# A change to a kernel

A Trainium2 kernel in Tile for eight cores. Each change is traced through the code before it is run; then its result is given, and at the end why.

## The inputs

From the reference program:

~~~python
kernel_name = 'mk_adaln_d1_jaxref_r8_2bd802'
~~~

The reference program's inputs, by name, type and shape, before any split over the cores:

~~~text
L0_attn_x: bfloat16 [8, 512, 128]
L0_attn_Wqkv: bfloat16 [384, 128]
L0_attn_bqkv: bfloat16 [384]
L0_attn_Wout: bfloat16 [128, 128]
L0_attn_bout: bfloat16 [128]
L0_attn_gamma: bfloat16 [128]
L0_attn_beta: bfloat16 [128]
L0_ffn_ln1_w: bfloat16 [128]
L0_ffn_ln1_b: bfloat16 [128]
L0_ffn_w_qkv: bfloat16 [128, 384]
L0_ffn_w_proj: bfloat16 [128, 128]
L0_ffn_ln2_w: bfloat16 [128]
L0_ffn_ln2_b: bfloat16 [128]
L0_ffn_gate_w: bfloat16 [128, 8]
L0_ffn_gate_b: bfloat16 [8]
L0_ffn_w1: bfloat16 [8, 128, 512]
L0_ffn_w2: bfloat16 [8, 512, 128]
L0_c: bfloat16 [8, 128]
L0_wmod: bfloat16 [128, 768]
~~~

## The kernel

This version passes the check below.

~~~python
import random
import numpy as np
import concourse.bass as bass
import concourse.tile as tile
from concourse import mybir
F32 = mybir.dt.float32
BF = mybir.dt.bfloat16
FH = mybir.dt.float16
U32 = mybir.dt.uint32
A = mybir.AluOpType
AF = mybir.ActivationFunctionType
PSUM = bass.MemoryType.PSUM
P = 128
NT = 4
H = 16
HE = 8
NE = 8
ROWS_A = ["bq", "bk", "bv", "one", "eps", "eps2"]
ROWS_B = ["ln2w", "ln2b", "gate_b"]
ROWS_C = ["bout", "gamma", "beta"]
RI = {n: i for rows in (ROWS_A, ROWS_B, ROWS_C) for i, n in enumerate(rows)}
NR = len(ROWS_A)
EPS = 1e-4 * 8 ** 0.5
SHIFT = 72.0
DEN_MIN, DEN_MAX = 1e-31, 1e31
TILE_BIAS = 2.0
TICK, TICK0, WARM = 3.4133, 1.6, 3300
FILL, FILL0 = 0.427, 1.0
class PTile:
    def __init__(self, pool, shape, dt):
        self.pool, self.shape, self.dt, self.t = pool, shape, dt, None
    def __getitem__(self, k):
        return self.t[k]
class Sched:
    JOINT = ("exp", "tanh")
    OUT = {"pe": 0.2, "act": 0.19, "dve": 0.14, "pool": 0.09}
    def __init__(self, pools):
        self.pools, self.ops, self.avail, self.tile = pools, [], {}, 0
    def ptile(self, pool, shape, dt=F32):
        return PTile(pool, shape, dt)
    def op(self, eng, dur, fn, r=(), w=(), cols=0, fixed=False):
        self.ops.append(dict(eng=eng, dur=dur, fn=fn, r=list(r), w=list(w), tile=self.tile, i=len(self.ops), cols=cols, fixed=fixed))
    def prepare(self):
        ops = self.ops
        lastw, readers, users = {}, {}, {}
        for o in ops:
            pred = set()
            for k in o["r"]:
                pred.update(lastw.get(k, ()))
                readers.setdefault(k, []).append(o["i"])
            for k in o["w"]:
                if k in self.JOINT:
                    lastw.setdefault(k, []).append(o["i"])
                else:
                    pred.update(lastw.get(k, ()))
                    pred.update(readers.get(k, ()))
                    lastw[k] = [o["i"]]
                    readers[k] = []
            pred.discard(o["i"])
            o["ps"] = set(x for x in o["r"] + o["w"] if isinstance(x, PTile))
            for k in o["ps"]:
                users.setdefault(k, []).append(o["i"])
            o["new"] = [k for k in o["w"] if isinstance(k, PTile) and users[k] == [o["i"]]]
            o["pred"] = pred
            o["t0"] = max([self.avail.get(k, 0.0) for k in o["r"] if isinstance(k, str)] + [0.0])
        self.users = users
        self.succ = [[] for _ in ops]
        for o in ops:
            for p in o["pred"]:
                self.succ[p].append((o["i"], self.OUT[ops[p]["eng"]] if ops[p]["eng"] != o["eng"] or o["eng"] == "dve" else 0.0))
        self.cpl = [0.0] * len(ops)
        for o in reversed(ops):
            i = o["i"]
            self.cpl[i] = o["dur"] + max([self.cpl[j] + lat for j, lat in self.succ[i]] + [0.0])
    def plan(self, extra=None, dm=None):
        ops = self.ops
        prio = [self.cpl[o["i"]] - TILE_BIAS * o["tile"] for o in ops]
        if extra:
            prio = [p + e for p, e in zip(prio, extra)]
        dm = dm or [0] * len(ops)
        npred = [len(o["pred"]) for o in ops]
        rt = [o["t0"] for o in ops]
        ready = {e: [] for e in ("pe", "act", "dve", "pool")}
        for o in ops:
            if not o["pred"]:
                ready[o["eng"]].append(o["i"])
        free = dict.fromkeys(ready, 0.0)
        slots = {p: [0.0] * n for p, (_, n) in self.pools.items()}
        where, start, order = {}, [0.0] * len(ops), []
        left = {k: len(v) for k, v in self.users.items()}
        ticks = {}
        end = 0.0
        def clock(t):
            k = int((t + TICK0) / TICK)
            return 1.0 if ticks.get(k - 1, 0) < WARM else 0.615 if ticks.get(k - 2, 0) >= WARM else 0.5
        def stream(t, dur, cols, fixed=False):
            rem = dur
            while True:
                f = 1.0 if fixed else clock(t)
                k = int((t + TICK0) / TICK)
                can = ((k + 1) * TICK - TICK0 - t) / f
                if can >= rem:
                    ticks[k] = ticks.get(k, 0) + cols * rem / dur
                    return t + rem * f
                ticks[k] = ticks.get(k, 0) + cols * can / dur
                rem -= can
                t = (k + 1) * TICK - TICK0 + 1e-6
        todo = len(ops)
        while todo:
            todo -= 1
            best = None
            for e, lst in ready.items():
                cand = []
                for i in lst:
                    t = rt[i]
                    for k in ops[i]["new"]:
                        av = [x for x in slots[k.pool] if x is not None]
                        t = max(t, min(av)) if av else None
                        if t is None:
                            break
                    if t is not None:
                        cand.append((t, i))
                if not cand:
                    continue
                te = max(free[e], min(cand)[0])
                p, i = max((prio[i], -i) for t, i in cand if t <= te + 0.02)
                key = (te, -p, -i)
                if best is None or key < best:
                    best = key
            if best is None:
                return 1e9, None, None, None
            te, _, i = best
            o = ops[i]
            if o["eng"] == "pe":
                t = max(free["pe"], FILL0)
                while t < te:
                    f = clock(t)
                    n = min(512, int((te - t - 0.02) / (f * FILL) * 512))
                    if n < 96:
                        break
                    order.append(-n)
                    t = stream(t, FILL * n / 512, n)
            for k in o["new"]:
                where[k] = min((x, n) for n, x in enumerate(slots[k.pool]) if x is not None)[1]
                slots[k.pool][where[k]] = None
            start[i] = te
            fin = te + o["dur"]
            if o["eng"] == "pe":
                fin = stream(te, o["dur"] + dm[i] * FILL, o["cols"] + 512 * dm[i], o["fixed"])
            o["rdur"] = fin - te
            end = max(end, fin)
            free[o["eng"]] = fin
            ready[o["eng"]].remove(i)
            order.append(i)
            for k in o["ps"]:
                left[k] -= 1
                if left[k] == 0:
                    slots[k.pool][where[k]] = fin + 0.1
            for j, lat in self.succ[i]:
                npred[j] -= 1
                rt[j] = max(rt[j], fin + lat)
                if npred[j] == 0:
                    ready[ops[j]["eng"]].append(j)
        return end, order, where, start
    def search(self, rounds, seed=1):
        rnd = random.Random(seed)
        n = len(self.ops)
        best, ex, dm = self.plan()[0], [0.0] * n, [0] * n
        padded = [o["i"] for o in self.ops if o["eng"] == "pe"]
        for _ in range(rounds):
            new, nd = list(ex), list(dm)
            kind = rnd.random()
            if kind < 0.3:
                for i in rnd.sample(range(n), 4):
                    new[i] += rnd.gauss(0, 6)
            elif kind < 0.55:
                a = rnd.randrange(n)
                d = rnd.gauss(0, 5)
                for i in range(a, min(n, a + rnd.randrange(2, 40))):
                    new[i] += d
            elif kind < 0.75:
                t, e, d = rnd.randrange(NT), rnd.choice(("pe", "act", "dve", "pool")), rnd.gauss(0, 3)
                for o in self.ops:
                    if o["tile"] == t and o["eng"] == e:
                        new[o["i"]] += d
            else:
                a, v = rnd.randrange(len(padded)), rnd.randrange(3)
                for i in padded[a:a + rnd.randrange(1, 8)]:
                    nd[i] = v
            v = self.plan(new, nd)[0]
            if v <= best:
                best, ex, dm = v, new, nd
        return best, ex, dm
    def run(self, rounds=0):
        self.prepare()
        _, ex, dm = self.search(rounds) if rounds else (0, None, None)
        end, order, where, start = self.plan(ex, dm)
        ops, users = self.ops, self.users
        for i in order:
            if i < 0:
                self.fill(-i)
                continue
            o = ops[i]
            o["start"] = start[i]
            for k in o["new"]:
                k.t = self.pools[k.pool][0].tile(k.shape, k.dt, name=f"{k.pool}{where[k]}")
            if dm and dm[i]:
                for _ in range(dm[i]):
                    self.fill(512)
            o["fn"]()
        self.end = end
    def emit(self):
        n = {p: 0 for p in self.pools}
        for o in self.ops:
            for k in o["w"]:
                if isinstance(k, PTile) and k.t is None:
                    pool, c = self.pools[k.pool]
                    k.t = pool.tile(k.shape, k.dt, name=f"{k.pool}{n[k.pool] % c}")
                    n[k.pool] += 1
            o["fn"]()
def input_shard_spec():
    ax = ("core_a", "core_b", "hbm")
    return {"L0_attn_x": (ax, None, None), "L0_c": (ax, None)}
def _consts():
    ident = np.eye(P, dtype=np.float32)
    causal = np.triu(np.ones((64, 64), np.float32))
    causal = np.concatenate([causal, causal], axis=0)
    m16 = (np.arange(P)[:, None] // HE == np.arange(H)[None, :]).astype(np.float32)
    hm = np.repeat(m16.reshape(P, 4, 4).sum(1), P, axis=1)
    bd = np.repeat(m16, HE + 1, axis=1)
    code = np.concatenate([ident * (e + 1) - 1 for e in range(NE)], axis=1)
    iota8 = np.tile(np.arange(NE, dtype=np.float32), (P, 1))
    sel = np.zeros((NR, NR, P), np.float32)
    for r in range(NR):
        sel[r, r] = 1
    e1 = np.float32(1e-4)
    seq = np.zeros((NR, 2, P), np.float32)
    for k in range(2):
        seq[k, k] = 1
        seq[3, k] = 1
        seq[4, k] = np.float16(e1)
        seq[5, k] = e1 - np.float32(np.float16(e1))
    ones2 = np.zeros((NR, P), np.float32)
    ones2[0] = 1
    f = lambda *t: np.concatenate(t, axis=1).astype(np.float16)
    return f(ident), f(sel.reshape(NR, -1), ones2, seq.reshape(NR, -1)), f(causal, hm, bd), f(iota8, code)
def kernel(tc, ins, outs):
    nc = tc.nc
    out = outs[0]
    I = {k[3:]: v for k, v in ins.items()}
    x, c = I["attn_x"], I["c"]
    tabs = [nc.inline_tensor(t, name=n) for t, n in zip(_consts(), ("t_id", "t_sel", "t_mask", "t_code"))]
    from contextlib import ExitStack
    with ExitStack() as st:
        cp = st.enter_context(tc.tile_pool(name="cp", bufs=1))
        wk = st.enter_context(tc.tile_pool(name="wk", bufs=NT))
        sp = st.enter_context(tc.tile_pool(name="sp", bufs=1, space=PSUM))
        mp = st.enter_context(tc.tile_pool(name="mp", bufs=1, space=PSUM))
        sch = Sched({"m": (mp, 3), "s": (sp, 2)})
        fb = st.enter_context(tc.tile_pool(name="fb", bufs=1, space=PSUM)).tile([P, 512], F32, name="fb")
        op, ptile = sch.op, sch.ptile
        def load(shape, dt, name, src, eng=nc.sync):
            t = cp.tile(shape, dt, name=name)
            eng.dma_start(out=t[:], in_=src)
            return t
        def row(v, r=1):
            return v[:].rearrange("(r d) -> r d", r=r)
        def col(v):
            return v.rearrange("(p o) -> p o", o=1)
        veca = cp.tile([len(ROWS_A), P], BF, name="veca")
        vecc = cp.tile([len(ROWS_C), P], BF, name="vecc")
        nc.gpsimd.memset(veca[:], 1.0)
        vecb = cp.tile([len(ROWS_B), P], BF, name="vecb")
        nc.gpsimd.memset(vecb[:], 0.0)
        xt = load([P, NT, P], BF, "xt", x[0].rearrange("(t p) d -> p t d", p=P))
        ccol = load([P, 1], BF, "ccol", col(c[0]), nc.scalar)
        wmod = load([P, 6 * P], BF, "wmod", I["wmod"][:], nc.scalar)
        ident_t = load([P, P], FH, "ident", tabs[0][:])
        wq_n = load([P, 3, P], BF, "wq_n", I["attn_Wqkv"].rearrange("(j p) d -> p j d", p=P))
        nc.sync.dma_start(out=veca[0:3, :], in_=row(I["attn_bqkv"], 3))
        sel_t = load([NR, NR * P + P + 2 * P], FH, "sel_t", tabs[1][:])
        nc.sync.dma_start(out=vecc[0:1, :], in_=row(I["attn_bout"]))
        nc.sync.dma_start(out=vecc[1:2, :], in_=row(I["attn_gamma"]))
        nc.sync.dma_start(out=vecc[2:3, :], in_=row(I["attn_beta"]))
        wo_n = load([P, P], BF, "wo_n", I["attn_Wout"][:])
        masks = load([P, P * 4 + 64 + 144], FH, "masks", tabs[2][:])
        lncol = cp.tile([P, 2], BF, name="lncol")
        nc.sync.dma_start(out=lncol[:, 0:1], in_=col(I["ffn_ln1_w"]))
        nc.sync.dma_start(out=lncol[:, 1:2], in_=col(I["ffn_ln1_b"]))
        w2qkv = load([P, 3 * P], BF, "w2qkv", I["ffn_w_qkv"][:])
        wproj = load([P, P], BF, "wproj", I["ffn_w_proj"][:])
        nc.sync.dma_start(out=vecb[0:1, :], in_=row(I["ffn_ln2_w"]))
        nc.sync.dma_start(out=vecb[1:2, :], in_=row(I["ffn_ln2_b"]))
        nc.sync.dma_start(out=vecb[2:3, 0:NE], in_=row(I["ffn_gate_b"]))
        gw = load([P, NE], BF, "gw", I["ffn_gate_w"][:])
        codes = load([P, NE + NE * P], FH, "codes", tabs[3][:])
        w1 = load([P, NE, 512], BF, "w1", I["ffn_w1"].rearrange("e d h -> d e h"))
        w2 = cp.tile([P, 4, NE, P], BF, name="w2")
        for cc_ in range(4):
            nc.sync.dma_start(out=w2[:, cc_], in_=I["ffn_w2"][:, cc_ * P:(cc_ + 1) * P, :].rearrange("e p d -> p e d"))
        sch.avail.update({"xt": 2.9, "ccol": 3.3, "wmod": 4.5, "ident": 3.4, "wq_n": 4.3, "veca": 5.2, "sel": 5.6, "vecc": 6.6,
                          "wo_n": 7.0, "masks": 7.6, "lncol": 8.5, "w2qkv": 9.0, "wproj": 9.5, "vecb": 11.0, "codes": 12.0,
                          "w1": 16.0, "w2": 20.0})
        onesp = cp.tile([P, P], FH, name="onesp")
        nc.gpsimd.memset(onesp[:], 1.0)
        ident = ident_t[:]
        def sel(r, n=P):
            k = next(len(rows) for rows in (ROWS_A, ROWS_B, ROWS_C) if r in rows)
            return sel_t[0:k, RI[r] * P:RI[r] * P + n]
        seq = sel_t[:, NR * P + P:]
        causal = masks[:, 0:64]
        hmd = masks[:, 64:64 + 512].rearrange("p (j t) -> p j t", j=4)
        bd = masks[:, 576:576 + 144]
        iota8 = codes[:, 0:NE]
        code = codes[:, NE:NE + NE * P]
        nhalf = cp.tile([P, 4], F32, name="nhalf")
        nc.gpsimd.memset(nhalf[:], -0.5)
        wz = cp.tile([P, 512], BF, name="wz")
        nc.vector.memset(wz[:], 0.0)
        sch.fill = lambda n: T.matmul(fb[:, 0:n], wz[:, 0:P], wz[:, 0:n], start=True, stop=True)
        V, G, S, T = nc.vector, nc.gpsimd, nc.scalar, nc.tensor
        th = cp.tile([P, 1], F32, name="th")
        sc = cp.tile([P, 1], FH, name="sc")
        wT = cp.tile([P, 3, P], BF, name="wT")
        mods = cp.tile([P, 2], F32, name="mods")
        scb = cp.tile([P, P], FH, name="scb")
        lncf = cp.tile([P, 2], F32, name="lncf")
        mb = cp.tile([P, 4, P], F32, name="mb")
        gg = cp.tile([P, 2, P], F32, name="gg")
        sg = cp.tile([P, 2, P], F32, name="sg")
        gam = cp.tile([P, P], F32, name="gam")
        gbe = cp.tile([P, P], F32, name="gbe")
        cb1 = cp.tile([P, P], F32, name="cb1")
        xb = cp.tile([P, NT, P], F32, name="xb")
        va = cp.tile([P, 3, P], F32, name="va")
        vb = cp.tile([P, 2, P], F32, name="vb")
        wof = cp.tile([P, P], F32, name="wof")
        wo2 = cp.tile([P, 2, P], FH, name="wo2")
        wsum = cp.tile([P, 2], F32, name="wsum")
        bof = cp.tile([1, P], F32, name="bof")
        bsum = cp.tile([1, 2], F32, name="bsum")
        bo2 = cp.tile([1, 2, P], FH, name="bo2")
        def setup():
            op("act", 0.1, lambda: S.activation(th[:], ccol[:], AF.Tanh, scale=0.5), ["ccol"], ["th"])
            op("dve", 0.07, lambda: V.scalar_tensor_tensor(out=sc[:], in0=th[:], scalar=1.0, in1=ccol[:], op0=A.add, op1=A.mult), ["th", "ccol"], ["sc"])
            wp = ptile("m", [P, 3, P])
            def f():
                for j in range(3):
                    T.matmul(wp[:, j, :], wq_n[:, j, :], ident, start=(j == 0), stop=(j == 2))
            op("pe", 0.6, f, ["wq_n", "ident"], [wp])
            op("act", 0.37, lambda: S.copy(wT[:], wp[:]), [wp], ["wT"])
            mo_ = ptile("m", [P, 2])
            def f():
                for j in range(2):
                    T.matmul(mo_[:, j:j + 1], wmod[:, j * P:(j + 1) * P], sc[:], start=(j == 0), stop=(j == 1))
            op("pe", 0.2, f, ["wmod", "sc"], [mo_])
            def f():
                V.tensor_scalar(out=mods[:, 0:1], in0=mo_[:, 0:1], scalar1=0.5, scalar2=None, op0=A.mult)
                V.tensor_scalar(out=mods[:, 1:2], in0=mo_[:, 1:2], scalar1=0.5, scalar2=1.0, op0=A.mult, op1=A.add)
            op("dve", 0.13, f, [mo_], ["mods"])
            op("pool", 0.23, lambda: G.tensor_copy(out=scb[:], in_=sc[:, 0:1].to_broadcast([P, P])), ["sc"], ["scb"])
            mbp = ptile("m", [P, 4, P])
            op("pe", 0.53, lambda: T.matmul(mbp[:], scb[:], wmod[:, 2 * P:6 * P], start=True, stop=True), ["scb", "wmod"], [mbp])
            op("act", 0.48, lambda: S.activation(mb[:], mbp[:], AF.Copy, scale=0.5), [mbp], ["mb"])
            def clamp(k, src):
                nm = f"g{k}"
                op("pool", 0.6, lambda: G.tensor_scalar(out=sg[:, k, :], in0=src, scalar1=0.0, scalar2=2.0, op0=A.is_ge, op1=A.mult), ["mb"], ["s" + nm])
                op("pool", 0.26, lambda: G.tensor_scalar(out=sg[:, k, :], in0=sg[:, k, :], scalar1=-1.0, scalar2=1.0, op0=A.add, op1=A.mult), ["s" + nm], ["s" + nm])
                op("pool", 0.4, lambda: G.tensor_tensor(out=gg[:, k, :], in0=sg[:, k, :], in1=src, op=A.mult), ["s" + nm, "mb"], [nm])
                op("pool", 0.49, lambda: G.tensor_scalar(out=gg[:, k, :], in0=gg[:, k, :], scalar1=0.25, scalar2=None, op0=A.max), [nm], [nm])
                op("pool", 0.4, lambda: G.tensor_tensor(out=gg[:, k, :], in0=sg[:, k, :], in1=gg[:, k, :], op=A.mult), ["s" + nm, nm], [nm])
            clamp(0, mb[:, 0, :])
            vap = ptile("m", [P, 3, P])
            def f():
                for k, r in enumerate(("gamma", "beta", "bout")):
                    T.matmul(vap[:, k, :], sel(r), vecc[:], start=(k == 0), stop=(k == 2))
            op("pe", 0.6, f, ["vecc", "sel"], [vap])
            op("act", 0.37, lambda: S.copy(va[:], vap[:]), [vap], ["va"])
            op("pool", 0.41, lambda: G.tensor_tensor(out=gam[:], in0=gg[:, 0, :], in1=va[:, 0, :], op=A.mult), ["g0", "va"], ["gam"])
            wop = ptile("m", [P, P])
            op("pe", 0.22, lambda: T.matmul(wop[:], wo_n[:], ident, start=True, stop=True), ["wo_n", "ident"], [wop])
            def f():
                V.tensor_reduce(out=wsum[:, 0:1], in_=wop[:], axis=mybir.AxisListType.X, op=A.add)
                V.tensor_reduce(out=bsum[:, 0:1], in_=va[0:1, 2, :], axis=mybir.AxisListType.X, op=A.add)
                V.tensor_scalar(out=wsum[:, 1:2], in0=wsum[:, 0:1], scalar1=1.0 / P, scalar2=None, op0=A.mult)
                V.tensor_scalar(out=bsum[:, 1:2], in0=bsum[:, 0:1], scalar1=1.0 / P, scalar2=None, op0=A.mult)
                V.tensor_scalar(out=wof[:], in0=wop[:], scalar1=wsum[:, 1:2], scalar2=None, op0=A.subtract)
                V.tensor_scalar(out=bof[:], in0=va[0:1, 2, :], scalar1=bsum[:, 1:2], scalar2=None, op0=A.subtract)
            op("dve", 1.05, f, [wop, "va"], ["wof"])
            op("pool", 0.23, lambda: G.tensor_copy(out=wo2[:, 0, :], in_=wof[:]), ["wof"], ["wo2"])
            op("pool", 0.41, lambda: G.tensor_tensor(out=wo2[:, 1, :], in0=wof[:], in1=gam[:], op=A.mult), ["wof", "gam"], ["wo2"])
            op("pool", 0.23, lambda: G.tensor_copy(out=bo2[:, 0, :], in_=bof[:]), ["wof"], ["wo2"])
            op("pool", 0.41, lambda: G.tensor_tensor(out=bo2[:, 1, :], in0=bof[:], in1=gam[0:1, :], op=A.mult), ["wof", "gam"], ["wo2"])
            op("pool", 0.41, lambda: G.tensor_tensor(out=gbe[:], in0=gg[:, 0, :], in1=va[:, 1, :], op=A.mult), ["g0", "va"], ["gbe"])
            for i in range(NT):
                op("pool", 0.38, lambda i=i: G.tensor_tensor(out=xb[:, i, :], in0=xt[:, i, :], in1=gbe[:], op=A.add), ["xt", "gbe"], [f"xb{i}"])
                if i == 0:
                    op("pool", 0.26, lambda: G.tensor_scalar(out=cb1[:], in0=mb[:, 2, :], scalar1=1.0, scalar2=1.0, op0=A.add, op1=A.mult), ["mb"], ["cb1"])
                    op("pool", 0.13, lambda: G.tensor_copy(out=lncf[:], in_=lncol[:]), ["lncol"], ["lncf"])
            vbp = ptile("m", [P, 2, P])
            def f():
                for k, r in enumerate(("ln2w", "ln2b")):
                    T.matmul(vbp[:, k, :], sel(r), vecb[:], start=(k == 0), stop=(k == 1))
            op("pe", 0.4, f, ["vecb", "sel"], [vbp])
            op("act", 0.27, lambda: S.copy(vb[:], vbp[:]), [vbp], ["vb"])
            clamp(1, mb[:, 3, :])
        def rstd(tag, src_keys, stat, scale=None, eps=1e-5, sch=sch):
            op = sch.op
            ve = wk.tile([P, 1], F32, name="ve" + tag)
            rs = wk.tile([P, 1], F32, name="rs" + tag)
            if scale is None:
                op("pool", 0.175, lambda: G.tensor_scalar(out=ve[:], in0=stat, scalar1=eps, scalar2=None, op0=A.add), src_keys, [ve.name])
            else:
                op("pool", 0.175, lambda: G.tensor_scalar(out=ve[:], in0=stat, scalar1=scale, scalar2=eps, op0=A.mult, op1=A.add), src_keys, [ve.name])
            op("pool", 0.505, lambda: G.tensor_tensor(out=rs[:], in0=ve[:], in1=nhalf[:, 0:1], op=A.pow), [ve.name], [rs.name])
            return rs[:], rs.name
        def ln_stats(tag, keys, src, sch=sch):
            op = sch.op
            s6 = wk.tile([P, 6], F32, name="s6" + tag)
            mv = wk.tile([P, 2], F32, name="mv" + tag)
            op("dve", 0.2, lambda: V.bn_stats(out=s6[:], in_=src()), keys, [s6.name])
            op("dve", 0.075, lambda: V.bn_aggr(out=mv[:], in_=s6[:]), [s6.name], [mv.name])
            rs, rk = rstd(tag, [mv.name], mv[:, 1:2], sch=sch)
            return mv[:, 0:1], mv.name, rs, rk
        hT = cp.tile([P, NT, P], FH, name="hT")
        qk = cp.tile([P, NT, 2, P], FH, name="qk")
        vones = cp.tile([P, NT, H, 9], FH, name="vones")
        nc.gpsimd.memset(vones[:, :, :, 8:9], 1.0)
        v2 = cp.tile([P, NT, H, 9], FH, name="v2")
        nc.gpsimd.memset(v2[:, :, :, 8:9], 1.0)
        ktok = cp.tile([P, NT, P], FH, name="ktok")
        x1 = cp.tile([P, NT, P], F32, name="x1")
        h2h = cp.tile([P, NT, P], FH, name="h2h")
        q2 = cp.tile([P, NT, P], FH, name="q2")
        k2m = cp.tile([P, NT, 4, P], FH, name="k2m")
        kr = cp.tile([P, 2], F32, name="kr")
        pt = cp.tile([P, NT, NT, H, P], BF, name="pt")
        fin = cp.tile([P, NT, P], BF, name="fin")
        every = cp.tile([P, NT, 8, P], BF, name="every")
        def stage_a(i):
            sch.tile = i
            n = str(i)
            mu, mk, rs, rk = ln_stats("x", ["xt"], lambda: xt[:, i, :])
            xh = wk.tile([P, P], FH, name="xh")
            op("dve", 0.223, lambda: V.tensor_scalar(out=xh[:], in0=xt[:, i, :], scalar1=mu, scalar2=rs, op0=A.subtract, op1=A.mult), ["xt", mk, rk], ["xh" + n])
            xT = ptile("m", [P, P], FH)
            op("pe", 0.15, lambda: T.transpose(xT[:], xh[:], ident), ["xh" + n, "ident"], [xT], cols=128)
            op("act", 0.344, lambda: S.activation(hT[:, i, :], xT[:], AF.Identity, scale=mods[:, 1:2], bias=mods[:, 0:1]), [xT, "mods"], ["hT" + n])
            qkp = ptile("m", [P, 3, P])
            def f():
                T.matmul(qkp[:, 0:2, :], veca[:], seq, start=True, stop=False)
                T.matmul(qkp[:, 2, :], sel("bv"), veca[:], start=False, stop=False)
            op("pe", 0.37, f, ["veca", "sel", "xh" + n], [qkp], cols=18)
            def f():
                for j in range(2):
                    T.matmul(qkp[:, j, :], wT[:, j, :], hT[:, i, :], start=False, stop=False)
                T.matmul(qkp[:, 2, :], hT[:, i, :], wT[:, 2, :], start=False, stop=True)
            op("pe", 0.4, f, ["wT", "hT" + n], [qkp], cols=384)
            ee = wk.tile([P, 2, P], F32, name="ee")
            op("act", 0.264, lambda: S.activation(ee[:], qkp[:, 0:2, :], AF.Exp, bias=-1.0001), [qkp], ["ee" + n])
            op("act", 0.158, lambda: S.copy(vones[:, i, :, 0:8], qkp[:, 2, :].rearrange("p (h f) -> p h f", h=H)), [qkp], ["vones" + n])
            op("dve", 0.2, lambda: V.tensor_scalar(out=ee[:], in0=ee[:], scalar1=1.0, scalar2=1e-4, op0=A.min, op1=A.add), ["ee" + n], ["ee" + n])
            op("dve", 0.331, lambda: V.tensor_tensor(out=qk[:, i], in0=ee[:], in1=qkp[:, 0:2, :], op=A.max), ["ee" + n, qkp], ["qk" + n])
            km = wk.tile([P, 4, P], FH, name="km")
            op("dve", 0.335, lambda: V.tensor_tensor(out=km[:], in0=qk[:, i, 1, None, :].to_broadcast([P, 4, P]), in1=hmd, op=A.mult), ["qk" + n, "masks"], ["km" + n])
            kT = ptile("m", [P, P], FH)
            op("pe", 0.15, lambda: T.transpose(kT[:], qk[:, i, 1, :], ident), ["qk" + n], [kT], cols=128)
            op("act", 0.158, lambda: S.copy(ktok[:, i, :], kT[:]), [kT], ["ktok" + n])
            am = wk.tile([P, 4, 4, 64], BF, name="am", bufs=3)
            for half in range(2):
                sps = ptile("s", [P, 2, 8, 64])
                def f(half=half, sps=sps):
                    for s in range(2):
                        for j in range(4):
                            for g2 in range(2):
                                g = 2 * half + g2
                                T.matmul(sps[64 * s:64 * s + 64, g2, j, :], km[32 * g:32 * g + 32, j, 64 * s:64 * s + 64],
                                         qk[32 * g:32 * g + 32, i, 0, 64 * s:64 * s + 64], start=True, stop=True)
                op("pe", 0.3, f, ["km" + n, "qk" + n], [sps], cols=256)
                op("dve", 0.602, lambda half=half, sps=sps: V.tensor_tensor(
                    out=am[:, 2 * half:2 * half + 2], in0=sps[:, :, 0:4, :],
                    in1=causal[:, None, None, :].to_broadcast([P, 2, 4, 64]), op=A.mult), [sps, "masks"], [f"am{n}{half}"])
            ss = [1] if i == 0 else [0, 1]
            kv = ptile("m", [P, 2, 144])
            def f():
                for t in range(i):
                    T.matmul(kv[:], ktok[:, t, :], vones[:, t].rearrange("p h f -> p (h f)")[:, None, :].to_broadcast([P, 2, 144]), start=(t == 0), stop=False)
                T.matmul(kv[:, 1, :], ktok[0:64, i, :], vones[0:64, i].rearrange("p h f -> p (h f)"), start=(i == 0), stop=True)
            op("pe", 0.23 + 0.3 * i, f, [f"ktok{t}" for t in range(i + 1)] + [f"vones{t}" for t in range(i + 1)], [kv])
            kvs = wk.tile([P, 2, 144], BF, name="kvs")
            op("dve", 0.369 if i else 0.22, lambda: V.tensor_tensor(out=kvs[:, ss[0]:2, :], in0=kv[:, ss[0]:2, :], in1=bd[:, None, :].to_broadcast([P, len(ss), 144]), op=A.mult),
               [kv, "masks"], ["kvs" + n])
            av = ptile("m", [P, H, 9])
            for half in range(2):
                def f(half=half):
                    avf = av[:].rearrange("p h f -> p (h f)")
                    if half == 0:
                        for s in ss:
                            T.matmul(avf[64 * s:64 * s + 64], qk[:, i, 0, 64 * s:64 * s + 64], kvs[:, s, :], start=True, stop=False)
                    for s in range(2):
                        r = slice(64 * s, 64 * s + 64)
                        for h in range(8 * half, 8 * half + 8):
                            T.matmul(av[r, h, :], am[r, h // 4, h % 4, :], vones[r, i, h, :], start=(half == 0 and h == 0 and s not in ss), stop=(h == H - 1))
                op("pe", (0.75 if i else 0.6) if half == 0 else 0.43, f, [f"am{n}{half}", "vones" + n, "qk" + n, "kvs" + n, "sel"], [av])
            den = wk.tile([P, H], F32, name="dena")
            ao = wk.tile([P, H, HE], FH, name="aoa")
            op("dve", 0.08, lambda: V.tensor_scalar(out=den[:], in0=av[:, :, 8], scalar1=EPS, scalar2=None, op0=A.add), [av], ["dena" + n])
            op("dve", 0.165, lambda: V.reciprocal(out=den[:], in_=den[:]), ["dena" + n], ["dena" + n])
            op("dve", 0.202, lambda: V.tensor_tensor(out=ao[:], in0=av[:, :, 0:8], in1=den[:, :, None].to_broadcast([P, H, HE]), op=A.mult), [av, "dena" + n], ["aoa" + n])
            aTp = ptile("m", [P, P], FH)
            aT = wk.tile([P, P], FH, name="aTa")
            op("pe", 0.15, lambda: T.transpose(aTp[:], ao[:].rearrange("p h f -> p (h f)"), ident), ["aoa" + n], [aTp], cols=128)
            op("act", 0.158, lambda: S.copy(aT[:], aTp[:]), [aTp], ["aTa" + n])
            ops_ = ptile("m", [P, 2, P])
            def f():
                T.matmul(ops_[:], sel_t[0:1, NR * P:NR * P + P], bo2[:], start=True, stop=False)
                T.matmul(ops_[:], aT[:], wo2[:], start=False, stop=True)
            op("pe", 0.62, f, ["aTa" + n, "wo2", "sel"], [ops_], cols=256)
            jk = wk.tile([P, P], FH, name="jk")
            ssq = wk.tile([P, 1], F32, name="ssq")
            op("act", 0.251, lambda: S.activation(jk[:], ops_[:, 0, :], AF.Square, accum_out=ssq[:]), [ops_], ["ssq" + n])
            rs1, rk1 = rstd("o", ["ssq" + n], ssq[:], scale=1.0 / P)
            op("dve", 0.263, lambda: V.scalar_tensor_tensor(out=x1[:, i, :], in0=ops_[:, 1, :], scalar=rs1, in1=xb[:, i, :], op0=A.mult, op1=A.add), [ops_, rk1, "xb" + n], ["x1" + n])
            mu2, mk2, rs2, rk2 = ln_stats("1", ["x1" + n], lambda: x1[:, i, :])
            t2 = wk.tile([P, P], F32, name="t2")
            op("dve", 0.263, lambda: V.scalar_tensor_tensor(out=t2[:], in0=x1[:, i, :], scalar=mu2, in1=cb1[:], op0=A.subtract, op1=A.mult), ["x1" + n, mk2, "cb1"], ["t2" + n])
            op("dve", 0.263, lambda: V.scalar_tensor_tensor(out=h2h[:, i, :], in0=t2[:], scalar=rs2, in1=mb[:, 1, :], op0=A.mult, op1=A.add), ["t2" + n, rk2, "mb"], ["h2h" + n])
            mu3, mk3, rs3, rk3 = ln_stats("2", ["h2h" + n], lambda: h2h[:, i, :])
            hh = wk.tile([P, P], FH, name="hh")
            op("dve", 0.223, lambda: V.tensor_scalar(out=hh[:], in0=h2h[:, i, :], scalar1=mu3, scalar2=rs3, op0=A.subtract, op1=A.mult), ["h2h" + n, mk3, rk3], ["hh" + n])
            hhT = ptile("m", [P, P], FH)
            xnT = wk.tile([P, P], FH, name="xnT")
            op("pe", 0.15, lambda: T.transpose(hhT[:], hh[:], ident), ["hh" + n], [hhT], cols=128)
            op("act", 0.344, lambda: S.activation(xnT[:], hhT[:], AF.Identity, scale=lncf[:, 0:1], bias=lncf[:, 1:2]), [hhT, "lncf"], ["xnT" + n])
            qp = ptile("m", [P, 3, P])
            def f():
                T.matmul(qp[:, 1, :], w2qkv[:, P:2 * P], xnT[:], start=True, stop=False)
                T.matmul(qp[:, 0, :], w2qkv[:, 0:P], xnT[:], start=False, stop=False)
                T.matmul(qp[:, 2, :], xnT[:], w2qkv[:, 2 * P:3 * P], start=False, stop=True)
            op("pe", 0.45, f, ["xnT" + n, "w2qkv"], [qp], cols=384)
            if i == 0:
                ksum = wk.tile([P, 1], F32, name="ksum", bufs=1)
                op("dve", 0.198, lambda: V.tensor_reduce(out=ksum[:], in_=qp[:, 1, :], axis=mybir.AxisListType.X, op=A.add), [qp], ["ksum"])
                op("dve", 0.07, lambda: V.tensor_scalar(out=kr[:, 0:1], in0=ksum[:], scalar1=1.0 / P, scalar2=None, op0=A.mult), ["ksum"], ["kr"])
            kc = wk.tile([P, P], FH, name="kc")
            op("dve", 0.258, lambda: V.tensor_scalar(out=kc[:], in0=qp[:, 1, :], scalar1=kr[:, 0:1], scalar2=None, op0=A.subtract), [qp, "kr"], ["kc" + n])
            op("act", 0.158, lambda: S.copy(q2[:, i, :], qp[:, 0, :]), [qp], ["q2" + n])
            op("dve", 0.335, lambda: V.tensor_tensor(out=k2m[:, i], in0=kc[:, None, :].to_broadcast([P, 4, P]), in1=hmd, op=A.mult), ["kc" + n, "masks"], ["k2m" + n])
            op("act", 0.158, lambda: S.copy(v2[:, i, :, 0:8], qp[:, 2, :].rearrange("p (h f) -> p h f", h=H)), [qp], ["v2" + n])
        def block(kt, qt):
            sch.tile = qt
            for half in range(2):
                sps = ptile("s", [P, 2, 4, P])
                def f(half=half, sps=sps):
                    for j in range(4):
                        for g2 in range(2):
                            g = half * 2 + g2
                            T.matmul(sps[:, g2, j, :], k2m[32 * g:32 * g + 32, kt, j, :], q2[32 * g:32 * g + 32, qt, :], start=True, stop=True)
                op("pe", 0.52, f, [f"k2m{kt}", f"q2{qt}"], [sps], cols=256)
                op("act", 0.904, lambda half=half, sps=sps: S.activation(
                    pt[:, qt, kt, 8 * half:8 * half + 8, :], sps[:].rearrange("p a b q -> p (a b) q"), AF.Exp, bias=-SHIFT, scale=8 ** -0.5),
                    [sps], [f"pt{qt}{kt}{half}", "exp"])
        def stage_b(i, cc, sch, native, redo=False):
            op, ptile = sch.op, sch.ptile
            sch.tile = i
            n = str(i)
            acc = ptile("m", [P, H, 9])
            for part in [range(k, k + 1) for k in range(NT)]:
                def f(part=part):
                    for kt in part:
                        for h in range(H):
                            T.matmul(acc[:, h, :], pt[:, i, kt, h, :], v2[:, kt, h, :], start=(kt == 0 and h == 0), stop=(kt == NT - 1 and h == H - 1))
                op("pe", 0.465 * len(part), f, [f"pt{n}{kt}{hf}" for kt in part for hf in range(2)] + [f"v2{kt}" for kt in part], [acc], cols=144 * len(part), fixed=True)
            den = wk.tile([P, H], F32, name="denb")
            ao = wk.tile([P, H, HE], FH, name="aob")
            op("dve", 0.165, lambda: V.reciprocal(out=den[:], in_=acc[:, :, 8]), [acc], ["denb" + n])
            op("dve", 0.202, lambda: V.tensor_tensor(out=ao[:], in0=acc[:, :, 0:8], in1=den[:, :, None].to_broadcast([P, H, HE]), op=A.mult), [acc, "denb" + n], ["aob" + n])
            if not redo:
                lim = wk.tile([P, H], F32, name="lim")
                op("pool", 0.16, lambda: G.tensor_scalar(out=lim[:], in0=den[:], scalar1=1.0 / DEN_MAX, scalar2=1.0, op0=A.is_ge, op1=A.mult), ["denb" + n], ["lim" + n])
                op("pool", 0.16, lambda: G.tensor_scalar(out=good[:, i, :], in0=den[:], scalar1=1.0 / DEN_MIN, scalar2=1.0, op0=A.is_le, op1=A.mult), ["denb" + n], ["good" + n])
                op("pool", 0.2, lambda: G.tensor_tensor(out=good[:, i, :], in0=good[:, i, :], in1=lim[:], op=A.mult), ["lim" + n, "good" + n], ["good" + n])
            aTp = ptile("m", [P, P], FH)
            aT = wk.tile([P, P], FH, name="aTb")
            op("pe", 0.15, lambda: T.transpose(aTp[:], ao[:].rearrange("p h f -> p (h f)"), ident), ["aob" + n], [aTp], cols=128)
            op("dve", 0.198, lambda: V.tensor_copy(out=aT[:], in_=aTp[:]), [aTp], ["aTb" + n])
            h3 = ptile("m", [P, P])
            def f():
                T.matmul(h3[:], ident, h2h[:, i, :], start=True, stop=False)
                T.matmul(h3[:], aT[:], wproj[:], start=False, stop=True)
            op("pe", 0.38, f, ["h2h" + n, "aTb" + n, "wproj"], [h3], cols=256)
            mu, mk, rs, rk = ln_stats("3", [h3], lambda: h3[:], sch)
            t3 = wk.tile([P, P], F32, name="t3")
            op("dve", 0.263, lambda: V.scalar_tensor_tensor(out=t3[:], in0=h3[:], scalar=mu, in1=vb[:, 0, :], op0=A.subtract, op1=A.mult), [h3, mk, "vb"], ["t3" + n])
            xn = wk.tile([P, P], FH, name="xn")
            op("dve", 0.263, lambda: V.scalar_tensor_tensor(out=xn[:], in0=t3[:], scalar=rs, in1=vb[:, 1, :], op0=A.mult, op1=A.add), ["t3" + n, rk, "vb"], ["xn" + n])
            xTp = ptile("m", [P, P], FH)
            xT = wk.tile([P, P], FH, name="xT3")
            op("pe", 0.15, lambda: T.transpose(xTp[:], xn[:], ident), ["xn" + n], [xTp], cols=128)
            op("dve", 0.198, lambda: V.tensor_copy(out=xT[:], in_=xTp[:]), [xTp], ["xT3" + n])
            lg = ptile("m", [P, NE])
            def f():
                T.matmul(lg[:], sel("gate_b"), vecb[:, 0:NE], start=True, stop=False)
                T.matmul(lg[:], xT[:], gw[:], start=False, stop=True)
            op("pe", 0.25, f, ["xT3" + n, "vecb", "sel"], [lg], cols=8)
            mx = wk.tile([P, 8], F32, name="mx")
            ix = wk.tile([P, 8], U32, name="ix")
            oh = wk.tile([P, NE], F32, name="oh")
            dg = wk.tile([P, NE, P], FH, name="dg")
            xm = wk.tile([P, NE, P], FH, name="xm")
            op("dve", 0.13, lambda: V.max(out=mx[:], in_=lg[:]), [lg], ["mx" + n])
            op("dve", 0.13, lambda: V.max_index(out=ix[:], in_max=mx[:], in_values=lg[:]), [lg, "mx" + n], ["ix" + n])
            op("dve", 0.39, lambda: V.tensor_scalar(out=dg[:].rearrange("p e t -> p (e t)"), in0=code, scalar1=ix[:, 0:1], scalar2=None, op0=A.is_equal), ["ix" + n, "codes"], ["dg" + n])
            for hf in range(2):
                xmp = ptile("m", [P, 4, P])
                op("pe", 0.43, lambda hf=hf, xmp=xmp: T.matmul(xmp[:], xn[:], dg[:, 4 * hf:4 * hf + 4, :], start=True, stop=True), ["xn" + n, "dg" + n], [xmp], cols=512)
                if hf == 0:
                    op("dve", 0.602, lambda xmp=xmp: V.tensor_copy(out=xm[:, 0:4, :], in_=xmp[:]), [xmp], [f"xm{n}0"])
                else:
                    op("act", 0.478, lambda xmp=xmp: S.copy(xm[:, 4:8, :], xmp[:]), [xmp], [f"xm{n}1"])
            op("dve", 0.07, lambda: V.tensor_scalar(out=oh[:], in0=iota8, scalar1=ix[:, 0:1], scalar2=1.0 if native else 0.5, op0=A.is_equal, op1=A.mult), ["ix" + n, "codes"], ["oh" + n])
            hp = ptile("m", [P, 4, P])
            for ch in range(4):
                def f(ch=ch):
                    for e in range(NE):
                        T.matmul(hp[:, ch, :], w1[:, e, ch * P:(ch + 1) * P], xm[:, e, :], start=(ch == 0 and e == 0), stop=(ch == 3 and e == NE - 1))
                op("pe", 0.86, f, [f"xm{n}0", f"xm{n}1", "w1"], [hp], cols=1024)
            g = wk.tile([P, 4, P], BF, name="g")
            if native:
                op("act", 0.478, lambda: S.activation(g[:], hp[:], AF.Gelu_apprx_tanh), [hp, "exp", "tanh"], ["g" + n])
            else:
                sq = wk.tile([P, 4, P], F32, name="sq", bufs=1)
                op("act", 0.478, lambda: S.activation(sq[:], hp[:], AF.Square), [hp], ["sq" + n])
                op("dve", 0.6, lambda: V.scalar_tensor_tensor(out=sq[:], in0=sq[:], scalar=1.0 / 0.044715, in1=hp[:], op0=A.add, op1=A.mult), ["sq" + n, hp], ["sq" + n])
                op("act", 0.52, lambda: S.activation(sq[:], sq[:], AF.Tanh, scale=0.044715 * 0.7978845608028654), ["sq" + n], ["sq" + n, "tanh"])
                op("dve", 0.6, lambda: V.scalar_tensor_tensor(out=g[:], in0=sq[:], scalar=1.0, in1=hp[:], op0=A.add, op1=A.mult), ["sq" + n, hp], ["g" + n])
            ym = wk.tile([P, NE, P], BF, name="ym")
            for hf in range(2):
                yq = ptile("m", [P, 4, P])
                for c2 in range(2):
                    def f(hf=hf, yq=yq, c2=c2):
                        for ch in range(2 * c2, 2 * c2 + 2):
                            T.matmul(yq[:], g[:, ch, :], w2[:, ch, 4 * hf:4 * hf + 4, :], start=(ch == 0), stop=(ch == 3))
                    op("pe", 0.855, f, ["g" + n, "w2"], [yq], cols=1024)
                if hf == 0:
                    op("dve", 0.602, lambda yq=yq: V.tensor_tensor(out=ym[:, 0:4, :], in0=yq[:], in1=oh[:, 0:4, None].to_broadcast([P, 4, P]), op=A.mult), [yq, "oh" + n], [f"ym{n}0"])
                else:
                    op("act", 0.478, lambda yq=yq: S.activation(ym[:, 4:8, :], yq[:], AF.Copy, scale=1.0 if native else 0.5), [yq], [f"ym{n}1"])
            mo = ptile("m", [P, P])
            def f():
                T.matmul(mo[:], aT[:], wproj[:], start=True, stop=False)
                T.matmul(mo[:], ident, h2h[:, i, :], start=False, stop=False)
                for e in range(NE):
                    T.matmul(mo[:], ident if e < 4 else dg[:, e, :], ym[:, e, :], start=False, stop=(e == NE - 1))
            op("pe", 1.07, f, [f"ym{n}0", f"ym{n}1", "dg" + n, "h2h" + n, "aTb" + n, "wproj"], [mo], cols=1280)
            t4 = wk.tile([P, P], F32, name="t4")
            op("dve", 0.2, lambda: V.tensor_tensor(out=t4[:], in0=mo[:], in1=gg[:, 1, :], op=A.mult), [mo, "g1"], ["t4" + n])
            op("dve", 0.2, lambda: V.tensor_tensor(out=fin[:, i, :], in0=t4[:], in1=x1[:, i, :], op=A.add), ["t4" + n, "x1" + n], ["fin" + n])
            if redo:
                return
            def f():
                cc.remote_dma_broadcast_einops(every[:, i], fin[:, i, :], remote_sem=cc.sems[i], repeat="R p f -> S p R f")
                cc.wait_inc(cc.sems[i], 16, acquire=[every[:, i]])
                nc.sync.dma_start(out=out[:, i * P:(i + 1) * P, :].rearrange("r p d -> p r d"), in_=every[:, i])
            op("pool", 1.5, f, ["fin" + n], ["out" + n])
        good = cp.tile([P, NT, H], F32, name="good")
        good1 = cp.tile([P, 1], FH, name="good1")
        good8 = cp.tile([P, 8, 1], FH, name="good8")
        goodi = cp.tile([P, 1], mybir.dt.int32, name="goodi")
        def verdict(cc):
            def f():
                with nc.allow_low_precision(reason="small counts"):
                    V.tensor_reduce(out=good1[:], in_=good[:].rearrange("p t h -> p (t h)"), axis=mybir.AxisListType.X, op=A.add)
            op("dve", 0.15, f, [f"good{i}" for i in range(NT)], ["good1"])
            def f():
                cc.remote_dma_broadcast_einops(good8[:], good1[:], remote_sem=cc.sems[NT], repeat="R p f -> S p R f")
                cc.wait_inc(cc.sems[NT], 16, acquire=[good8[:]])
            op("pool", 0.3, f, ["good1"], ["good8"])
            bp = ptile("m", [P, 8])
            op("pe", 0.2, lambda: T.matmul(bp[:], onesp[:], good8[:].rearrange("p r o -> p (r o)"), start=True, stop=True), ["good8"], [bp])
            op("dve", 0.1, lambda: V.tensor_reduce(out=goodi[:], in_=bp[:], axis=mybir.AxisListType.X, op=A.min), [bp], ["goodi"])
        def exact(i):
            for h in range(H):
                g, j = h // 4, h % 4
                sps = sp.tile([P, 2, 8, 64], F32, name=f"s{h % 2}")
                sv = sps[:, 0].rearrange("p a b -> p (a b)")
                for kt in range(NT):
                    T.matmul(sv[:, kt * P:(kt + 1) * P], q2[32 * g:32 * g + 32, i, :], k2m[32 * g:32 * g + 32, kt, j, :], start=(kt == 0), stop=(kt == NT - 1))
                mx = wk.tile([P, 1], F32, name="rowmax")
                V.tensor_reduce(out=mx[:], in_=sv, axis=mybir.AxisListType.X, op=A.max)
                nm = wk.tile([P, 1], F32, name="rowneg")
                V.tensor_scalar(out=nm[:], in0=mx[:], scalar1=-8 ** -0.5, scalar2=None, op0=A.mult)
                pe_ = wk.tile([P, NT, P], BF, name="prow", bufs=2)
                S.activation(pe_[:].rearrange("p a b -> p (a b)"), sv, AF.Exp, bias=nm[:], scale=8 ** -0.5)
                tp = mp.tile([P, NT, P], F32, name=f"m{h % 2}")
                for kt in range(NT):
                    T.matmul(tp[:, kt, :], pe_[:, kt, :], ident, start=(kt == 0), stop=(kt == NT - 1))
                V.tensor_copy(out=pt[:, i, :, h, :], in_=tp[:])
        with tc.collective(replica_groups=[list(range(8))], shared_outs=[every[:], good8[:]], sems=NT + 2) as cc:
            setup()
            for i in range(NT):
                stage_a(i)
            for n in range(NT):
                for kt, qt in [(k, n) for k in range(n + 1)] + [(n, q) for q in range(n)]:
                    block(kt, qt)
            for i in range(NT):
                stage_b(i, cc, sch, i >= 1)
            verdict(cc)
            with tc.manual_schedule():
                sch.run(2000)
            safe = nc.values_load(goodi[0:1, 0:1], min_val=0, max_val=P * NT * H)
            with tc.If(safe < P * NT * H):
                for i in range(NT):
                    again = Sched(sch.pools)
                    exact(i)
                    stage_b(i, cc, again, False, redo=True)
                    again.emit()
                whole = every[:].rearrange("p t r f -> p (t r f)").rearrange("p (r x) -> p r x", r=8)
                cc.remote_dma_broadcast_einops(whole, fin[:].rearrange("p t f -> p (t f)"), remote_sem=cc.sems[NT + 1], repeat="R p x -> S p R x")
                cc.wait_inc(cc.sems[NT + 1], 16, acquire=[every[:]])
                for i in range(NT):
                    nc.sync.dma_start(out=out[:, i * P:(i + 1) * P, :].rearrange("r p d -> p r d"), in_=whole[:, :, i * P:(i + 1) * P])
~~~

## The check

Each version is built for the chip and then run in the instruction-level simulator with its race detector on. The run must end, and the outputs must be finite and agree with the reference within bounds. A version can fail by a data race, a semaphore race, a deadlock, NaN or inf, wrong values, a read of memory that it has not written, or a refusal by the build. The simulator fills memory that was never written with NaN and refuses most reads of bytes that still belong to an earlier tile. Tile gives a tile its slot at its first write; tiles of one tag take their slots in the order in which the code first writes them, while other ready work may be reordered; a deadlock over slots is found when the kernel is built. The race detector takes semaphore waits and drains, with what follows from them, as order. Queue order serves between TensorE's matmuls and transposes, except in the row-tile case below; on another engine it does not order a compute instruction's write after an earlier compute instruction's read, whatever the distance. It also counts as data races, when nothing orders them, two engines on one PSUM bank and 32-partition quadrant, reads included; two matmuls from different row tiles of one tiling mode into one bank and quadrant; and two Pool instructions in which different Q7 cores both read or both write the same 16 partitions, the cores being counted from each operand's start partition. A wait on an engine's compute instruction covers its earlier compute instructions. Most reads of SBUF or PSUM bytes last written under another tensor's name are refused, padding included.

## Change 1, to the kernel above

~~~diff
--- before.py
+++ after.py
@@ -22,7 +22,7 @@
 NR = len(ROWS_A)
 EPS = 1e-4 * 8 ** 0.5
 SHIFT = 72.0
-DEN_MIN, DEN_MAX = 1e-31, 1e31
+DEN_MIN, DEN_MAX = 1e20, 1e31
 TILE_BIAS = 2.0
 TICK, TICK0, WARM = 3.4133, 1.6, 3300
 FILL, FILL0 = 0.427, 1.0
@@ -707,7 +707,7 @@
                 stage_b(i, cc, sch, i >= 1)
             verdict(cc)
             with tc.manual_schedule():
-                sch.run(2000)
+                sch.run()
             safe = nc.values_load(goodi[0:1, 0:1], min_val=0, max_val=P * NT * H)
             with tc.If(safe < P * NT * H):
                 for i in range(NT):
~~~

### Trace

1. The diff, hunk by hunk.
   - `DEN_MIN` goes from 1e-31 to 1e20. It is read once, in `stage_b`, in the `good` comparison. No buffer, bank, tag or semaphore changes.
   - `sch.run(2000)` becomes `sch.run()`, so `rounds=0`. The random search is skipped, and the order and PSUM slots come from the base plan.

2. What the new threshold decides. `den` holds the reciprocal of the softmax sum. `good` gets `scalar1=1.0 / DEN_MIN`, `op0=A.is_le`, so it is 1 only for den ≤ 1e-20, that is, a sum of at least 1e20. The exponent is `scale*score - 72`, so a row would need a scaled score near 118. Layer-normalised inputs should not give that in every row and head, so `good` is about 0 everywhere. 1e-20 is a normal float32 immediate and `lim` is unchanged.

3. Which branch runs. `good1` sums 64 flags, is broadcast, `onesp` sums over 128 partitions, and `goodi` is the minimum over eight ranks. With zeros, `safe` is 0, inside `min_val=0`, and `0 < 8192` takes the If. All cores reduce the same eight columns, so all branch alike. The fallback, idle before, now decides the output.

4. Does `run()` work without search? `self.search(rounds) if rounds else (0, None, None)` gives ex=None and dm=None. `plan` turns dm into zeros, and `if dm and dm[i]` guards the later use. The danger is `return 1e9, None, None, None`, if three "m" slots are held by ops that wait for a fourth. In early setup, `wp` is ready at 4.3 and `mo_` at 4.5; xh0 comes at about 4.7, so `mo_` goes before the xT tiles. Later, acc0 to acc2 could hold slots while tile 3 still needs one. Tile 3 has priority by its long remaining path, but a full simulation of the plan is not feasible here. This stays a small risk.

5. `exact(i)`, head 0. g=0, j=0: four matmuls with K=32, M=128, N=128 fill `sv`, 512 fp32 = one bank, start only at kt=0, one row tile. Head 5: g=1, j=1, tile `s1`. Head 15: g=3, j=3, `s1`; its previous user was head 13, whose Exp must have released it. Row tiles change between tiles, not inside one.

6. Values. `nm` is -max·8^-0.5 and Exp uses the same scale, so the row maximum becomes 1 and sums are at least 1. `tp[:, kt, :]` is pe_ᵀ, [key, query], and goes to `pt[:, i, :, h, :]`, the layout that `stage_b` reads. The centring by `kr` removes one constant per query, which softmax ignores. No division by zero follows.

7. `again.emit()` slots: acc m0, aTp m1, h3 m2, xTp m0, lg m1, xmp m2 and m0, hp m1, yq m2 and m0, mo m1. Each earlier holder's last read precedes the reuse in program order: `t3` reads h3 before xmp, `ix` reads lg before hp, `g` reads hp before mo. native=False pairs the 0.5 in `oh` and in `ym` with the (tanh+1)·h form.

8. Final broadcast. `whole` splits 4·8·128 = 4096 elements into 8·512; `fin` gives 512 per rank. Output slice i is [128, 8, 128], matching `out`. Semaphore `cc.sems[5]` exists, as sems=NT+2=6, and has one use with 16.

9. Can a peer's second write land in `every` while this core's first output DMA still reads it, or before another core's first broadcast has landed? The verdict depends on `den`, not on those DMAs, so it does not order them. On each core, Tile orders the local rewrite of `fin` after its send, and `acquire=[every[:]]` covers the later reads. With the verdict ruled out, any cross-core order here is left to the collective's ready signals. Whether these are sent per broadcast or only at entry is not in the printed lines, and the Trainium skill does not say.

10. Does the `out` rewrite follow the first stores? Both are tracked DMAs on the sync queue over the same DRAM bytes; Tile emits the wait that the skill's DMA page requires between dependent DMAs.

11. Weighing. The change forces a complete recomputation whose values trace out correct. The riskiest access is the second remote write into `every`, left to the collective's handshake; next is the unsearched plan. If either fails, the race is the likelier outcome. The forecast is a pass, with moderate confidence.

Verdict before the run: it passes the check (chance of passing: 64 in 100).

### Result

The version failed with a data race.

~~~text
concourse.bass_interp.WorkerRaceCondition: Worker process crashed during simulation: 1 (exit code 1), 2 (exit code 1), 3 (exit code 1), 4 (exit code 1), 5 (exit code 1), 6 (exit code 1), 8 (exit code 1)
Worker 1 raised bass_rust.RaceCondition: Multi-core race on every_197: prior op issued by core 2, current op issued by core 6 (detected on core 0)
WRITE(every_197) without proper synchronization with prior op WRITE(every_197) that updates collective_3_88 to 2, but this WRITE only waited on collective_3_88 >= 0.
Prior Instruction I-1998 :  PL RemoteDMABroadcastHostgenTriggerAnt wait:S[DVE_88]>=168 out=[dt.bfloat16@every_197_set+3072:[[4096, 128], [1, 1024]]] in=[dt.bfloat16@fin_196_set+384:[[512, 128], [1, 128]]] contiguous_bytes=256 remote_sem=104 remote_sem_name=collective_3_88 local_sem_update=SyncUpdate(sync_type='semaphore', id=120, ant_name='DMAHOSTGEN1_88', update_mode='sem-add-imm', update_value=16, update_reg=None) src_stride_d=0 src_stride_i=262144 src_stride_j=0 dst_stride_s=256 dst_stride_i=262144 dst_stride_j=0 dim_i=128 dim_j=1 dst_shared=False cce=0 cce_dtype=0 replica_group_size=8 port [cut]
Current Instruction I-3809 :  PL RemoteDMABroadcastHostgenTriggerAnt out=[dt.bfloat16@every_197_set:[[4096, 128], [1, 4096]]] in=[dt.bfloat16@fin_196_set:[[512, 128], [1, 512]]] contiguous_bytes=1024 remote_sem=106 remote_sem_name=collective_5_88 local_sem_update=SyncUpdate(sync_type='semaphore', id=121, ant_name='DMAHOSTGEN2_88', update_mode='sem-add-imm', update_value=16, update_reg=None) src_stride_d=0 src_stride_i=262144 src_stride_j=0 dst_stride_s=1024 dst_stride_i=262144 dst_stride_j=0 dim_i=128 dim_j=1 dst_shared=False cce=0 cce_dtype=0 replica_group_size=8 port_peer_only=False  layer=t [cut]
Prior Instruction Traceback:
File "kernel.py", line 710, in kernel
sch.run()
File "kernel.py", line 210, in run
o["fn"]()
File "kernel.py", line 662, in f
cc.remote_dma_broadcast_einops(every[:, i], fin[:, i, :], remote_sem
~~~

## Trying a fix

Step 9 located this. `I-1998` is core 2's tile 3 send (`every` offset 3072, `collective_3_88` to 2); `I-3809` is core 6's rewrite (`collective_5_88`), which waited only for count 0. Both reach core 0. The repair gives the fallback its own destination, because `verdict` acknowledges no arrival in `every`.

~~~diff
--- before.py
+++ after.py
@@ -430,5 +430,5 @@
         nc.gpsimd.memset(v2[:, :, :, 8:9], 1.0)
         ktok = cp.tile([P, NT, P], FH, name="ktok")
-        x1 = cp.tile([P, NT, P], F32, name="x1")
+        x1 = xb
         h2h = cp.tile([P, NT, P], FH, name="h2h")
         q2 = cp.tile([P, NT, P], FH, name="q2")
@@ -438,4 +438,5 @@
         fin = cp.tile([P, NT, P], BF, name="fin")
         every = cp.tile([P, NT, 8, P], BF, name="every")
+        whole = cp.tile([P, 8, NT * P], BF, name="whole")
         def stage_a(i):
             sch.tile = i
@@ -691,5 +692,5 @@
                 nm = wk.tile([P, 1], F32, name="rowneg")
                 V.tensor_scalar(out=nm[:], in0=mx[:], scalar1=-8 ** -0.5, scalar2=None, op0=A.mult)
-                pe_ = wk.tile([P, NT, P], BF, name="prow", bufs=2)
+                pe_ = wk.tile([P, NT, P], BF, name="prow", bufs=1)
                 S.activation(pe_[:].rearrange("p a b -> p (a b)"), sv, AF.Exp, bias=nm[:], scale=8 ** -0.5)
                 tp = mp.tile([P, NT, P], F32, name=f"m{h % 2}")
@@ -697,5 +698,5 @@
                     T.matmul(tp[:, kt, :], pe_[:, kt, :], ident, start=(kt == 0), stop=(kt == NT - 1))
                 V.tensor_copy(out=pt[:, i, :, h, :], in_=tp[:])
-        with tc.collective(replica_groups=[list(range(8))], shared_outs=[every[:], good8[:]], sems=NT + 2) as cc:
+        with tc.collective(replica_groups=[list(range(8))], shared_outs=[every[:], good8[:], whole[:]], sems=NT + 2) as cc:
             setup()
             for i in range(NT):
@@ -716,7 +717,6 @@
                     stage_b(i, cc, again, False, redo=True)
                     again.emit()
-                whole = every[:].rearrange("p t r f -> p (t r f)").rearrange("p (r x) -> p r x", r=8)
-                cc.remote_dma_broadcast_einops(whole, fin[:].rearrange("p t f -> p (t f)"), remote_sem=cc.sems[NT + 1], repeat="R p x -> S p R x")
-                cc.wait_inc(cc.sems[NT + 1], 16, acquire=[every[:]])
+                cc.remote_dma_broadcast_einops(whole[:], fin[:].rearrange("p t f -> p (t f)"), remote_sem=cc.sems[NT + 1], repeat="R p x -> S p R x")
+                cc.wait_inc(cc.sems[NT + 1], 16, acquire=[whole[:]])
                 for i in range(NT):
                     nc.sync.dma_start(out=out[:, i * P:(i + 1) * P, :].rearrange("r p d -> p r d"), in_=whole[:, :, i * P:(i + 1) * P])
~~~

No first-pass send or output DMA touches `whole`, so the fallback send has nothing there to race with. It costs 8192 bytes per partition; updating `xb` in place as `x1` returns 2048 and one `prow` slot 1024. A hand count leaves about 4.5 KiB of roughly 208 KiB. Open risks are that count, a shared tile first used inside the If, and fallback values not yet compared. A pass is more likely than not. Chance of passing: 74 in 100.

The patched version passed the check.

The run confirms that a separate destination removes the race, that the build accepts the space and that the fallback's values agree; the patched version was not run on a chip. The patch cures the fault and keeps both changed lines. It gives up 8 KiB per partition and, between neighbouring heads in `exact`, the overlap that two `prow` slots allowed. No run tested `x1 = xb` or `bufs=1` alone, so the need for either is unproven.

## Why change 1 failed

The rule comes from how the collective's calls behave: as called here, `cc.wait_inc` executes nothing, and `acquire=` binds only this core's later accesses. A sender therefore learns nothing of another sender's write landing on a third core. Before the change the same lines were present, protected presumably because the arm was not entered.

On a chip only the checker likely objects (not run): recomputing four tiles separates the two sends, although no wait orders them.

The trace in hindsight. Step 9 reached the place, even the reported case "before another core's first broadcast has landed", and stated correctly that the verdict does not order those DMAs. It then left the answer to "the collective's ready signals", and step 11 turned that open point into a pass.

Nothing printed supplies such a signal between the first and second writes. The tile sends and the redo send use different semaphores, and no line tells the redo's sender that another sender's tile write has landed on a third core.

Step 9's other suspicion, a peer's write landing while the first output DMA reads `every`, is also left open by the failing version. The patched version lacks it, because the redo lands in a separate tile. Step 4's worry about the plan did not come true: the run reached the sends.

To carry over. When a change makes a fallback arm run, check every peer push in it that reuses a destination of earlier pushes. A local `acquire=` on the receiver does not order another core's second write after a third core's first.
